# A change to a kernel

A Trainium2 kernel in raw Bass. Each change is traced through the code before it is run; then its result is given, and at the end why.

## The inputs

The reference program's inputs, by name, type and shape:

~~~text
x: float32 [3125, 128]
src: int32 [53125]
dst: int32 [53125]
edge_attr_128: float32 [53125, 128]
L0_gnn_W_fs: float32 [128, 64]
L0_gnn_b_fs: float32 [64]
L0_gnn_W_gn: float32 [128, 128]
L0_gnn_b_gn: float32 [128]
L0_gnn_W_gin: float32 [64, 128]
L0_gnn_b_gin: float32 [128]
L1_gnn_u: float32 [16, 128]
L1_gnn_W1: float32 [128, 512]
L1_gnn_b1: float32 [128]
L1_gnn_W2: float32 [128, 384]
L1_gnn_b2: float32 [128]
~~~

## The kernel

This version passes the check below. Parts that the changes do not touch are left out, as marked.

~~~python
import concourse.bass as bass
from concourse import mybir
from contextlib import ExitStack
N_NODES, N_EDGES, F, FE = 3125, 53125, 128, 64
P = 128
NT = -(-N_NODES // P)
NPAD = NT * P
TG = 4
GROUPS = [range(t, min(t + TG, NT)) for t in range(0, NT, TG)]
NG = len(GROUPS)
AHEAD = 2
CH = 512
TPC = CH // P
RING = 4
RING2 = 8
NCH = -(-N_EDGES // (CH * RING2)) * RING2
EPAD = NCH * CH
HALF = EPAD // 2
NCH1 = NCH // 2
EC = EPAD // P
TPG = TPC - 1
NSPLIT = 3
HC = EC // NCH1
EPS = 1e-5
DST_PAD = NPAD
MID = 2048
SKIP = 1 << 17
def gnn_program(nc, x, src1, src_hot, src2, dst, edge_t, w_fs, b_fs, w_gn, b_gn, w_gin, b_gin, u, w1_t, b1,
                w2_t, b2, out):
    fp32, bf16, i32, u8 = mybir.dt.float32, mybir.dt.bfloat16, mybir.dt.int32, mybir.dt.uint8
    fp16 = mybir.dt.float16
    ALU = mybir.AluOpType
    ACT = mybir.ActivationFunctionType
    with ExitStack() as ctx:
        def sb(name, shape, dt=fp32):
            return ctx.enter_context(nc.sbuf_tensor(name, shape, dt))
        def sem(name):
            return ctx.enter_context(nc.semaphore(name))
        def sems(name, n):
            return [sem(f"{name}{i}") for i in range(n)]
        p_tab = nc.dram_tensor("p_tab", (NPAD, FE), fp32).ap()
        b_tab = nc.dram_tensor("b_tab", (NPAD, F), fp32).ap()
        same_dram = nc.dram_tensor("same_dram", (1, EPAD), u8).ap()
        max_rows = nc.dram_tensor("max_rows", (HALF, 2 * FE), fp32).ap()
        seed_rows = nc.dram_tensor("seed_rows", (EPAD, F), fp32).ap()
        sum_rows = nc.dram_tensor("sum_rows", (EPAD, F), fp32).ap()
# ... lines 47 to 53 left out
        ident_bf = sb("ident_bf", [P, P], bf16)
        ident_h = sb("ident_h", [P, P], fp16)
# ... lines 56 to 71 left out
        stats = sb("stats", [P, NT, 6])
        mv = sb("mv", [P, NT, 2])
        std = sb("std", [P, NT])
        rstd = sb("rstd", [P, NT])
        shift = sb("shift", [P, NT])
        h = sb("h", [P, 2, TG, F])
        agg2_t = sb("agg2_t", [P, 2, TG, P])
        res = sb("res", [P, 2, TG, F])
        p_out = sb("p_out", [P, NT, FE])
        agg1 = p_out
        carry = sb("carry", [P, FE])
        carried = ht[:, :, 0:FE]
        agg1_t = sb("agg1_t", [FE, 2, TG, P])
        place = sb("place", [P, HALF], u8)
        same1 = place[:, :]
        ab = place[:, 0:4 * NT * 2 * F].bitcast(fp32).rearrange("p (t c) -> p t c", t=NT)
        agg2 = ab
        dst_hi = sb("dst_hi", [P, EC], bf16)
        dst_lo = sb("dst_lo", [P, EC], bf16)
        same_row = sb("same_row", [P, EC], u8)
        same2 = sb("same2", [P, EPAD], u8)
        sizes = [2 * NT * NSPLIT * FE, 2 * NT * P, 2 * 2 * NT * 2 * P, 4 * NT * FE]
        ends = [sum(sizes[:n + 1]) for n in range(len(sizes))]
        parts, node_wide, hot_src, rest = (same2[:, e - n:e].bitcast(dt)
                                           for e, n, dt in zip(ends, sizes, (bf16, fp16, bf16, fp32)))
        parts = parts.rearrange("p (t c) -> p t c", t=NT)
        node_wide = node_wide.rearrange("p (t e) -> p t e", t=NT)
        hot_src = hot_src.rearrange("p (k t h e) -> p k t h e", k=2, t=NT, h=2)
        rest = rest.rearrange("p (t f) -> p t f", t=NT)
        src_i = sb("src_i", [P, NCH1, 2], i32)
        src_m = sb("src_m", [P, 2, 2], fp16)
        row_parts = sb("row_parts", [P, 2, NSPLIT, 2, FE], bf16)
        hot_lo = sb("hot_lo", [P, 2, HC, P], bf16)
        hot_hi = sb("hot_hi", [P, 2, HC, NT], bf16)
        count = sb("count", [NT, P])
        upto = sb("upto", [NT, P])
        end_row = sb("end_row", [NT, P])
        before = sb("before", [NT, 1])
        seg_end = sb("seg_end", [P, NT])
# ... lines 111 to 133 left out
        ps = [ctx.enter_context(nc.psum_tensor(f"ps{i}", [P, 2 * CH], fp32)) for i in range(4)]
        bank = [ps[i // 2][:, (i % 2) * CH:(i % 2 + 1) * CH] for i in range(8)]
        hist = bank[4][0:NT, 0:P]
        seg_ps = bank[4][:, P:P + 2 * NT]
        before_ps = bank[4][0:NT, 2 * P:2 * P + 1]
        bias_ps = bank[5][:, 0:2 * F]
        row_ps = bank[5][:, 0:2 * NSPLIT * FE]
        src_ps = [bank[6 + k][:, 0:P].bitcast(fp16).rearrange("p (h e) -> p h e", h=2) for k in range(2)]
        x_loaded = sems("x_loaded", NG)
        w0_loaded = sem("w0_loaded")
        w12_loaded = sem("w12_loaded")
        dst_loaded = sem("dst_loaded")
        mid_loaded = sem("mid_loaded")
# ... lines 147 to 159 left out
        b_made = sem("b_made")
        a_ready = sem("a_ready")
        b_ready = sem("b_ready")
# ... lines 163 to 180 left out
        src_loaded = sem("src_loaded")
# ... lines 182 to 184 left out
        parts_ready = sem("parts_ready")
        staged = sem("staged")
        spread = sem("spread")
        hot_src_ready = sem("hot_src_ready")
        row_made = sem("row_made")
        row_split = sem("row_split")
        zeroed = sem("zeroed")
        pick1_loaded = sems("pick1_loaded", RING)
        got1 = sems("got1_", RING)
        turn = sem("turn")
        rows_t = sem("rows_t")
        hot_ready = sem("hot_ready")
        hist_added = sem("hist_added")
# ... lines 198 to 214 left out
        b_stored = sem("b_stored")
        seeded = sem("seeded")
        pick2_loaded = sems("pick2_loaded", RING2)
        got2 = sems("got2_", RING2)
# ... lines 219 to 222 left out
        summed = sem("summed")
# ... lines 224 to 233 left out
        out_prod = sem("out_prod")
        out_pre = sem("out_pre")
        out_ready = sem("out_ready")
        out_stored = sem("out_stored")
        max_rows_half = max_rows.rearrange("r (h f) -> (r h) f", h=2)
        block = ctx.enter_context(nc.Block())
        @block.sync
        def _(sp):
            x_v = x.rearrange("(t p) f -> p t f", p=P)
            def load_row(to, row, done):
                sp.dma_start(to, row.unsqueeze(0).to_broadcast([P, to.shape[-1]])).then_inc(done, 16)
            for q, g in enumerate(GROUPS):
                sp.dma_start(xs[:, g.start:g.stop, :], x_v[:, g.start:g.stop, :]).then_inc(x_loaded[q], 16)
# ... lines 247 to 249 left out
                    sp.dma_start(dst_before[:, :], dst[:, 0:EPAD].rearrange("o (p c) -> (o p) c", p=P)
                                 ).then_inc(dst_loaded, 16)
                if q == 1:
                    sp.dma_start(w0[:, 0:FE], w_fs).then_inc(w0_loaded, 16)
                    load_row(bias_p[:, :], b_fs, w0_loaded)
                    sp.dma_start(w0[:, FE:], w_gn).then_inc(w0_loaded, 16)
            sp.dma_start(src_i[:, :, :].rearrange("p g h -> p (g h)"), src_hot).then_inc(src_loaded, 16)
            seed_blocks = seed_rows.rearrange("(g p r) f -> g p (r f)", p=P, r=2 * TPC)
            def feed1(i, k):
                g = RING * i + k
                if not isinstance(i, int):
                    sp.wait_ge(got1[k], 16 * 2 * TPG * i)
                sp.dma_start(pick[:, k, 0:2 * TPG], src1[bass.ds(g, 1), :, :].rearrange("o p c -> (o p) c")
                             ).then_inc(pick1_loaded[k], 16)
            def zero1(i, k):
                g = RING * i + k
                sp.dma_start(seed_blocks[bass.ds(g, 1), :, :].rearrange("o p c -> (o p) c"), zeros[:, :]
                             ).then_inc(zeroed, 16)
# ... lines 268 to 277 left out
            for q, g in enumerate(GROUPS):
                sp.wait_ge(p_relued, q + 1)
                sp.dma_start(p_v[:, g.start:g.stop, :], p_out[:, g.start:g.stop, :]).then_inc(p_stored, 16)
            sp.dma_start(mid_i[:, :], dst[0:1, HALF:HALF + 1].to_broadcast([P, 1])).then_inc(mid_loaded, 16)
            load_row(bias_g2[:, 0, :], b_gn, w12_loaded)
            load_row(bias_g2[:, 1, :], b_gin, w12_loaded)
            load_row(bias_12[:, 0, :], b1, w12_loaded)
            load_row(bias_12[:, 1, :], b2, w12_loaded)
            sp.dma_start(wgin[:, :], w_gin).then_inc(w12_loaded, 16)
            sp.dma_start(w1[:, :, :], w1_t.rearrange("(b p) f -> p b f", p=P)).then_inc(w12_loaded, 16)
            sp.dma_start(w2[:, :, :], w2_t.rearrange("(b p) f -> p b f", p=P)).then_inc(w12_loaded, 16)
            sp.dma_start(u0[:, :], u[0:1, :].rearrange("o f -> f o"), allow_slow_non_contiguous=True).then_inc(w12_loaded, 16)
            sp.wait_ge(consts, 1)
            for k in range(RING):
# ... lines 292 to 296 left out
            for k in range(RING):
                sp.wait_ge(stored1[k], 16 * (NCH1 // RING))
            sp.dma_start(carry[:, :], max_rows[HALF - 1:HALF, 0:FE].to_broadcast([P, FE])).then_inc(carry_loaded, 16)
            b_v = b_tab.rearrange("(t p) f -> p t f", p=P)
            sp.wait_ge(row_made, NCH1)
            piece = EPAD // NG // P * P
            for q, g in enumerate(GROUPS):
                e0, e1 = q * piece, (q + 1) * piece if q + 1 < NG else EPAD
                sp.wait_ge(agg1_got[q], 16 * len(g))
                sp.dma_start(same2[:, e0:e1], same_dram[0:1, e0:e1].to_broadcast([P, e1 - e0])).then_inc(same2_loaded, 16)
                sp.wait_ge(b_ready, q + 1)
                sp.dma_start(b_v[:, g.start:g.stop, :], ab[:, g.start:g.stop, F:2 * F]).then_inc(b_stored, 16)
            seed_chunks = seed_rows.rearrange("(c p r) f -> c p (r f)", p=P, r=TPC)
            def feed2(i, k):
                c, k4 = RING2 * i + k, k % RING
                if not isinstance(i, int):
                    sp.wait_ge(got2[k], 16 * TPC * i)
                elif k < RING:
                    sp.wait_ge(got1[k], 16 * 2 * TPG * (NCH1 // RING))
                sp.dma_start(pick[:, k, 0:TPC], src2[bass.ds(c, 1), :, :].rearrange("o p c -> (o p) c")
                             ).then_inc(pick2_loaded[k], 16)
                if not isinstance(i, int) or k >= RING:
                    sp.wait_ge(summed, c - RING + 1)
                sp.dma_start(edges[:, k4, :], edge_t[bass.ds(c, 1), :, :].rearrange("o p c -> (o p) c")
                             ).then_inc(edges_loaded[k4], 16)
                if isinstance(i, int) and k == 0:
                    sp.wait_ge(seeded, 16 * NT)
                sp.dma_start(seeds[:, k4, :, :].rearrange("p r f -> p (r f)"),
                             seed_chunks[bass.ds(c, 1), :, :].rearrange("o p c -> (o p) c")
                             ).then_inc(seeds_loaded[k4], 16)
            for k in range(RING2):
                feed2(0, k)
# ... lines 329 to 338 left out
            sp.dma_start(out[N_NODES - left:, :], xs[0:left, NT - 1, :]).then_inc(out_stored, 16)
            sp.wait_ge(out_stored, 16 * (sum(g.start < N_NODES // P for g in GROUPS) + 1))
        @block.gpsimd
        def _(pool):
# ... lines 343 to 382 left out
            for k in range(RING):
                pool.wait_ge(stored1[k], 16 * (NCH1 // RING))
            for t in range(NT):
                nc.gpsimd.indirect_dma_start(
                    out=agg1[:, t, :], out_offset=None, in_=max_rows_half[:, :],
                    in_offset=bass.IndirectOffsetOnAxis(ap=max_at[:, t:t + 1], axis=0),
                ).then_inc(agg1_got[t // TG], 16)
            pool.wait_ge(zeroed, 16 * NCH1)
            for t in range(NT):
                pool.wait_ge(a_ready, t // TG + 1)
                nc.gpsimd.indirect_dma_start(
                    out=seed_rows[:, :], out_offset=bass.IndirectOffsetOnAxis(ap=seed_at[:, t:t + 1], axis=0),
                    in_=ab[:, t, 0:F], in_offset=None, bounds_check=EPAD - 1, oob_is_err=False,
                ).then_inc(seeded, 16)
            pool.wait_ge(b_stored, 16 * NG)
            pool.wait_ge(rows_t, NCH1)
            def gather2(i, k):
                c = RING2 * i + k
                pool.wait_ge(pick2_loaded[k], 16 * i + 16)
                if not isinstance(i, int):
                    pool.wait_ge(summed, c - RING2 + 1)
                pool.sem_inc(turn, 1)
                for j in range(TPC):
                    nc.gpsimd.indirect_dma_start(
                        out=rows[:, k, j, :], out_offset=None, in_=b_tab[:, :],
                        in_offset=bass.IndirectOffsetOnAxis(ap=pick[:, k, j:j + 1], axis=0),
                    ).then_inc(got2[k], 16)
            for k in range(RING2):
                gather2(0, k)
# ... lines 412 to 414 left out
            for k in range(RING):
                pool.wait_ge(stored2[k], 16 * (NCH // RING))
            pool.wait_ge(b_stored, 16 * NG)
            for t in range(NT):
                nc.gpsimd.indirect_dma_start(
                    out=agg2[:, t, 0:F], out_offset=None, in_=sum_rows[:, :],
                    in_offset=bass.IndirectOffsetOnAxis(ap=last_at[:, t:t + 1], axis=0),
                ).then_inc(agg2_got[t // TG], 16)
        @block.scalar
        def _(act):
            def norm_std(q, phase):
                n, g = phase * NG + q, GROUPS[q]
                act.wait_ge(var_done, n + 1)
                nc.scalar.activation(std[:, g.start:g.stop], mv[:, g.start:g.stop, 1], ACT.Sqrt,
                                     bias=eps[:, 0:1]).then_inc(std_done, 1)
            def relu_ht(q, phase):
                n, g = phase * NG + q, GROUPS[q]
                act.wait_ge(ht_made, n + 1)
                nc.scalar.activation(ht[:, g.start:g.stop, :].rearrange("p t f -> p (t f)"),
                                     bank[n % 2][:, 0:len(g) * P], ACT.Relu).then_inc(ht_ready, 1)
            act.wait_ge(dve_consts, 1)
            nc.scalar.activation(std[:, 0:1], eps[:, 0:1], ACT.Sqrt).then_inc(act_warm, 1)
            act.wait_ge(act_warm, 1)
            for q in range(AHEAD):
                norm_std(q, 0)
# ... lines 440 to 451 left out
            def store1(i, k):
                g = RING * i + k
                act.wait_ge(back1, g + 1)
                if not (isinstance(i, int) and i == 0):
                    act.wait_ge(stored1[k], 16 * i)
                nc.scalar.copy(back[:, k, :], bank[2 + k % 2]).then_inc(copied1, 1)
                act.wait_ge(copied1, g + 1)
                act.dma_start(max_chunks[bass.ds(g, 1), :, :].rearrange("o p c -> (o p) c"), back[:, k, :]
                              ).then_inc(stored1[k], 16)
            def split_row(i, k):
                g = RING * i + k
                act.wait_ge(row_made, g + 1)
                if not (isinstance(i, int) and g < 2):
                    act.wait_ge(rows_t, g - 1)
                nc.scalar.copy(row_parts[:, k % 2, :, :, :],
                               row_ps.rearrange("p (h s f) -> p s h f", h=2, s=NSPLIT)).then_inc(row_split, 1)
# ... lines 468 to 479 left out
            def copy_agg1(q):
                m = len(GROUPS[q])
                act.wait_ge(agg1_turned, q + 1)
                if q >= 2:
                    act.wait_ge(gin_done, q - 1)
                nc.scalar.copy(agg1_t[:, q % 2, 0:m, :].rearrange("p t f -> p (t f)"), bank[2][0:FE, 0:m * P]
                               ).then_inc(agg1_t_ready, 1)
# ... lines 487 to 489 left out
            for q, g in enumerate(GROUPS):
                relu_ht(q, 1)
                if q + AHEAD < NG:
                    copy_agg1(q + AHEAD)
                act.wait_ge(b_made, q + 1)
                nc.scalar.copy(ab[:, g.start:g.stop, F:2 * F],
                               bank[6][:, 0:len(g) * F].rearrange("p (t f) -> p t f", f=F)).then_inc(b_ready, 1)
                if q + AHEAD < NG:
                    norm_std(q + AHEAD, 1)
            sum_chunks = sum_rows.rearrange("(c p r) f -> c p (r f)", p=P, r=TPC)
            def relu2(i, k):
                c = RING2 * i + k
                act.wait_ge(pre_ready, c + 1)
                nc.scalar.activation(msg[:, k % 2, :], msg[:, k % 2, :], ACT.Relu).then_inc(relued, 1)
            def store2(i, k):
                c, k4 = RING2 * i + k, k % RING
                act.wait_ge(back2, c + 1)
                if not isinstance(i, int) or c >= RING:
                    act.wait_ge(stored2[k4], 32 * i + 16 * (k // RING))
                nc.scalar.copy(back[:, k4, :], bank[4 + k % 2]).then_inc(copied2, 1)
                act.wait_ge(copied2, c + 1)
                act.dma_start(sum_chunks[bass.ds(c, 1), :, :].rearrange("o p c -> (o p) c"), back[:, k4, :]
                              ).then_inc(stored2[k4], 16)
            for k in range(RING2):
                relu2(0, k)
                if k > 0:
                    store2(0, k - 1)
            with act.Fori(1, NCH // RING2) as i:
                for k in range(RING2):
                    relu2(i, k)
                    store2(i if k else i - 1, (k - 1) % RING2)
            store2(NCH // RING2 - 1, RING2 - 1)
            for q, g in enumerate(GROUPS):
                m = len(g)
                act.wait_ge(agg2_turned, q + 1)
                if q >= 2:
                    act.wait_ge(out_prod, q - 1)
                nc.scalar.copy(agg2_t[:, q % 2, 0:m, :].rearrange("p t f -> p (t f)"), bank[7][:, 0:m * P]
                               ).then_inc(agg2_t_ready, 1)
        @block.vector
        def _(dve):
# ... lines 531 to 533 left out
            dve.wait_ge(iota_ready, 1)
            nc.vector.tensor_scalar(node_m[:, :], node_i[:, :], MID, None, ALU.subtract).then_inc(node_m_ready, 1)
            def norm_stats(q, phase):
                n, g = phase * NG + q, GROUPS[q]
                for t in g:
                    last = nc.vector.bn_stats(stats[:, t, :], xs[:, t, :])
                last.then_inc(stats_done, 1)
                dve.wait_ge(stats_done, n + 1)
                for t in g:
                    last = nc.vector.bn_aggr(mv[:, t, :], stats[:, t, :])
                last.then_inc(var_done, 1)
            def norm_scale(q, phase):
                n, g = phase * NG + q, GROUPS[q]
                g0, g1 = g.start, g.stop
                dve.wait_ge(std_done, n + 1)
                nc.vector.reciprocal(rstd[:, g0:g1], std[:, g0:g1]).then_inc(rstd_done, 1)
                dve.wait_ge(rstd_done, n + 1)
                nc.vector.scalar_tensor_tensor(out=shift[:, g0:g1], in0=mv[:, g0:g1, 0], scalar=-1.0,
                                               in1=rstd[:, g0:g1], op0=ALU.mult, op1=ALU.mult
                                               ).then_inc(norm_ready, 1)
            def make_p(q):
                g = GROUPS[q]
                m = len(g)
                dve.wait_ge(p_made, q + 1)
                nc.vector.tensor_tensor(p_out[:, g.start:g.stop, :],
                                        bank[2 + q % 2][:, 0:m * FE].rearrange("p (t f) -> p t f", f=FE),
                                        bias_p[:, :].unsqueeze(1).to_broadcast([P, m, FE]), ALU.add).then_inc(p_pre, 1)
                dve.wait_ge(p_pre, q + 1)
                nc.vector.tensor_scalar_max(p_out[:, g.start:g.stop, :], p_out[:, g.start:g.stop, :], 0.0
                                            ).then_inc(p_relued, 1)
# ... lines 564 to 566 left out
            dve.wait_ge(dst_loaded, 32)
            nc.vector.tensor_tensor(same_row[:, :], dst_now[:, :], dst_before[:, :], ALU.is_equal).then_inc(same_made, 1)
            for q in range(NG):
                norm_scale(q, 0)
# ... lines 571 to 579 left out
            nc.vector.tensor_copy(ident_bf[:, :], ident[:, :])
            nc.vector.tensor_copy(ident_h[:, :], ident[:, :]).then_inc(idents_ready, 1)
            def stage(i, k):
                g = RING * i + k
                if not (isinstance(i, int) and g < 2):
                    dve.wait_ge(spread, g - 1)
                nc.vector.tensor_scalar(src_m[:, k % 2, :], src_i[:, bass.ds(g, 1), :].rearrange("p o h -> p (o h)"),
                                        MID, None, ALU.subtract).then_inc(staged, 1)
            dve.wait_ge(src_loaded, 16)
            stage(0, 0)
            stage(0, 1)
            dve.wait_ge(hi_made, 1)
            nc.vector.tensor_tensor(rest[:, :, :], p_out[:, :, :], parts[:, :, 0:FE], ALU.subtract).then_inc(rest_made, 1)
            for q, g in enumerate(GROUPS):
                dve.wait_ge(g_made, q + 1)
# ... lines 595 to 601 left out
            nc.vector.tensor_scalar(dst_hi_i[:, :], dst_now[:, :], 7, None, ALU.arith_shift_right)
            nc.vector.tensor_scalar(dst_lo_i[:, :], dst_now[:, :], P - 1, None, ALU.bitwise_and).then_inc(split_dst, 1)
            dve.wait_ge(split_dst, 1)
            nc.vector.tensor_copy(dst_hi[:, :], dst_hi_i[:, :])
# ... lines 606 to 613 left out
            dve.wait_ge(w12_loaded, 16 * 8)
            nc.vector.tensor_copy(u0_wide[:, :], u0[:, 0:1].to_broadcast([P, P])).then_inc(u0_ready, 1)
            nc.vector.tensor_tensor(bias_g[:, :], bias_g2[:, 0, :], bias_g2[:, 1, :], ALU.add).then_inc(bias_ready, 1)
            dve.wait_ge(bias_ready, 1)
# ... lines 618 to 623 left out
            def hots(i, k):
                g = RING * i + k
                dve.wait_ge(spread, g + 1)
                if not (isinstance(i, int) and g < 2):
                    dve.wait_ge(row_made, g - 1)
                nc.vector.tensor_tensor(hot_src[:, k % 2, :, :, :],
                                        src_ps[k % 2].unsqueeze(1).to_broadcast([P, NT, 2, P]),
                                        node_wide[:, :, :].unsqueeze(2).to_broadcast([P, NT, 2, P]), ALU.is_equal
                                        ).then_inc(hot_src_ready, 1)
# ... lines 633 to 673 left out
            def link(ins):
                step[0] += 1
                ins.then_inc(seg_step, 1)
                dve.wait_ge(seg_step, step[0])
# ... lines 678 to 703 left out
            def nlink(ins):
                nstep[0] += 1
                ins.then_inc(node_step, 1)
                dve.wait_ge(node_step, nstep[0])
            def clean_agg1(q):
                g0, g1 = GROUPS[q].start, GROUPS[q].stop
                dve.wait_ge(agg1_got[q], 16 * (g1 - g0))
                nlink(nc.vector.tensor_tensor(agg1[:, g0:g1, :], agg1[:, g0:g1, :],
                                              filled[:, g0:g1].unsqueeze(2).to_broadcast([P, g1 - g0, FE]), ALU.mult))
                nc.vector.tensor_tensor(agg1[:, g0:g1, :], agg1[:, g0:g1, :], carried[:, g0:g1, :], ALU.max
                                        ).then_inc(agg1_ready, 1)
            def add_gin(q):
                g0, g1 = GROUPS[q].start, GROUPS[q].stop
                dve.wait_ge(gin_done, q + 1)
                nc.vector.tensor_tensor(xs[:, g0:g1, :], xs[:, g0:g1, :],
                                        bank[3][:, 0:(g1 - g0) * F].rearrange("p (t f) -> p t f", f=F), ALU.add
                                        ).then_inc(x1_ready, 1)
                dve.wait_ge(x1_ready, q + 1)
            def norm(q):
                n = NG + q
                norm_scale(q, 1)
                dve.wait_ge(norm_ready, n + 1)
                dve.wait_ge(ht_made, n - 1)
                for j, t in enumerate(GROUPS[q]):
                    last = nc.vector.tensor_scalar(h[:, n % 2, j, :], xs[:, t, :], rstd[:, t:t + 1], shift[:, t:t + 1],
                                                   ALU.mult, ALU.add)
                last.then_inc(h_ready, 1)
# ... lines 731 to 746 left out
                                        bias_a[:, :].unsqueeze(1).to_broadcast([P, g1 - g0, F]), ALU.add
                                        ).then_inc(a_ready, 1)
                if q + AHEAD < NG:
                    norm(q + AHEAD)
            def fill2(i, k):
                c = RING2 * i + k
                peeled = isinstance(i, int)
                dve.wait_ge(seeds_t, c + 1)
                if not peeled or k > 0:
                    dve.wait_ge(filled2, c)
                nc.vector.tensor_tensor_scan(fill[:, k % 2, :], same2[:, bass.ds(CH * c, CH)], bank[k % 2],
                                             fill[:, (k + 1) % 2, CH - 1:CH], ALU.mult, ALU.add
                                             ).then_inc(filled2, 1)
            def join2(i, k):
                c = RING2 * i + k
                peeled = isinstance(i, int)
                dve.wait_ge(summed, c + 1)
                dve.wait_ge(filled2, c + 1)
                if not peeled or k >= 2:
                    dve.wait_ge(scanned2, c - 1)
                nc.vector.tensor_tensor(msg[:, k % 2, :], fill[:, k % 2, :], bank[2 + k % 2], ALU.add
                                        ).then_inc(pre_ready, 1)
            def scan2(i, k):
                c = RING2 * i + k
                peeled = isinstance(i, int) and i == 0
                dve.wait_ge(relued, c + 1)
                if not peeled or k > 0:
                    dve.wait_ge(scanned2, c)
                if not peeled or k >= 2:
                    dve.wait_ge(back2, c - 1)
                nc.vector.tensor_tensor_scan(scan[:, k % 2, :], same2[:, bass.ds(CH * c, CH)], msg[:, k % 2, :],
                                             scan[:, (k + 1) % 2, CH - 1:CH], ALU.mult, ALU.add
                                             ).then_inc(scanned2, 1)
            dve.wait_ge(same2_loaded, 16 * NG)
            for k in range(RING2):
                fill2(0, k)
                if k > 0:
                    scan2(0, k - 1)
                join2(0, k)
            with dve.Fori(1, NCH // RING2) as i:
                for k in range(RING2):
                    fill2(i, k)
                    scan2(i if k else i - 1, (k - 1) % RING2)
                    join2(i, k)
            scan2(NCH // RING2 - 1, RING2 - 1)
            def clean_agg2(q):
                g0, g1 = GROUPS[q].start, GROUPS[q].stop
                dve.wait_ge(agg2_got[q], 16 * (g1 - g0))
                nc.vector.tensor_tensor(agg2[:, g0:g1, 0:F], agg2[:, g0:g1, 0:F],
                                        filled[:, g0:g1].unsqueeze(2).to_broadcast([P, g1 - g0, F]), ALU.mult
                                        ).then_inc(agg2_ready, 1)
            clean_agg2(0)
            for q in range(NG):
# ... lines 800 to 804 left out
                nc.vector.tensor_tensor(res[:, q % 2, 0:m, :],
                                        bank[q][:, 0:m * F].rearrange("p (t f) -> p t f", f=F),
                                        bias_y[:, :].unsqueeze(1).to_broadcast([P, m, F]), ALU.add).then_inc(out_pre, 1)
                dve.wait_ge(out_pre, q + 1)
                nc.vector.scalar_tensor_tensor(out=xs[:, g0:g1, :].rearrange("p t f -> p (t f)"),
# ... lines 810 to 813 left out
        def _(pe):
            def turn_h(q, phase):
                n = phase * NG + q
                pe.wait_ge(h_ready, n + 1)
                if n >= 2:
                    pe.wait_ge(ht_ready, n - 1)
                for j in range(len(GROUPS[q])):
                    last = nc.tensor.transpose(bank[n % 2][:, j * P:(j + 1) * P], h[:, n % 2, j, :], ident[:, :])
                last.then_inc(ht_made, 1)
            def times(to, q, weights, made, stop=True):
                w = weights.shape[-1]
                for j, t in enumerate(GROUPS[q]):
                    last = nc.tensor.matmul(to[:, j * w:(j + 1) * w], ht[:, t, :], weights, start=True, stop=stop)
                last.then_inc(made, 1)
# ... lines 828 to 846 left out
            def spread_src(i, k):
                g = RING * i + k
                pe.wait_ge(staged, g + 1)
                if not (isinstance(i, int) and g < 2):
                    pe.wait_ge(hot_src_ready, g - 1)
                for half in range(2):
                    last = nc.tensor.transpose(src_ps[k % 2][:, half, :],
                                               src_m[:, k % 2, half:half + 1].to_broadcast([P, P]), ident_h[:, :])
                last.then_inc(spread, 1)
            def make_rows(i, k):
                g = RING * i + k
                pe.wait_ge(hot_src_ready, g + 1)
                if not (isinstance(i, int) and g < 1):
                    pe.wait_ge(row_split, g)
                for half in range(2):
                    for t in range(NT):
                        last = nc.tensor.matmul(row_ps[:, half * NSPLIT * FE:(half + 1) * NSPLIT * FE],
                                                hot_src[:, k % 2, t, half, :], parts[:, t, :],
                                                start=(t == 0), stop=(t == NT - 1))
                last.then_inc(row_made, 1)
# ... lines 867 to 917 left out
            def turn_agg1(q):
                pe.wait_ge(agg1_ready, q + 1)
                if q > 0:
                    pe.wait_ge(agg1_t_ready, q)
                for j, t in enumerate(GROUPS[q]):
                    last = nc.tensor.transpose(bank[2][0:FE, j * P:(j + 1) * P], agg1[:, t, :], ident[:, :])
                last.then_inc(agg1_turned, 1)
            def gin(q):
                pe.wait_ge(agg1_t_ready, q + 1)
                if q > 0:
                    pe.wait_ge(x1_ready, q)
                for j in range(len(GROUPS[q])):
                    last = nc.tensor.matmul(bank[3][:, j * F:(j + 1) * F], agg1_t[:, q % 2, j, :], wgin[:, :],
                                            start=True, stop=True)
                last.then_inc(gin_done, 1)
# ... lines 933 to 935 left out
            for q in range(NG):
# ... lines 937 to 940 left out
                if q > 0:
                    pe.wait_ge(b_ready, q)
                times(bank[6], q, w1[:, 1, :], b_made)
                if q + AHEAD < NG:
                    gin(q + AHEAD)
                if q > 0:
                    pe.wait_ge(a_ready, q)
                times(bank[5], q, w1[:, 0, :], a_made)
            pe.wait_ge(x1_ready, NG)
            pe.wait_ge(ht_ready, 2 * NG)
            def front2(i, k):
                c, k4 = RING2 * i + k, k % RING
                peeled = isinstance(i, int)
                pe.wait_ge(seeds_loaded[k4], 32 * i + 16 * (k // RING) + 16)
                if not peeled or k >= 2:
                    pe.wait_ge(filled2, c - 1)
                for j in range(TPC):
                    last = nc.tensor.transpose(bank[k % 2][:, j::TPC], seeds[:, k4, j, :], ident[:, :])
                last.then_inc(seeds_t, 1)
                pe.wait_ge(edges_loaded[k4], 32 * i + 16 * (k // RING) + 16)
                if not peeled or k >= 2:
                    pe.wait_ge(pre_ready, c - 1)
                nc.tensor.matmul(bank[2 + k % 2], w1[:, 2, :], edges[:, k4, :], start=True, stop=False)
                pe.wait_ge(got2[k], 16 * TPC * (i + 1))
                for j in range(TPC):
                    last = nc.tensor.matmul(bank[2 + k % 2][:, j * P:(j + 1) * P], rows[:, k, j, :], ident[:, :],
                                            start=False, stop=(j == TPC - 1))
                last.then_inc(summed, 1)
            def back_2(i, k):
                c = RING2 * i + k
                peeled = isinstance(i, int) and i == 0
                pe.wait_ge(scanned2, c + 1)
                if not peeled or k >= 2:
                    pe.wait_ge(copied2, c - 1)
                for j in range(TPC):
                    last = nc.tensor.transpose(bank[4 + k % 2][:, j * P:(j + 1) * P], scan[:, k % 2, j::TPC],
                                               ident[:, :])
                last.then_inc(back2, 1)
            for k in range(RING2):
                front2(0, k)
                if k > 0:
                    back_2(0, k - 1)
            with pe.Fori(1, NCH // RING2) as i:
                for k in range(RING2):
                    front2(i, k)
                    back_2(i if k else i - 1, (k - 1) % RING2)
            back_2(NCH // RING2 - 1, RING2 - 1)
            pe.wait_ge(pre_ready, NCH)
            pe.wait_ge(copied2, NCH)
            for q in range(NG):
                for j, t in enumerate(GROUPS[q]):
                    nc.tensor.matmul(bank[q][:, j * F:(j + 1) * F], ht[:, t, :], w2[:, 0, :], start=(j == 0), stop=False)
            def turn_agg2(q):
                pe.wait_ge(agg2_ready, q + 1)
                if q > 0:
                    pe.wait_ge(agg2_t_ready, q)
                for j, t in enumerate(GROUPS[q]):
                    last = nc.tensor.transpose(bank[7][:, j * P:(j + 1) * P], agg2[:, t, 0:F], ident[:, :])
                last.then_inc(agg2_turned, 1)
# ... lines 1000 to 1006 left out
def kernel(x, src, dst, edge_attr_128, L0_gnn_W_fs, L0_gnn_b_fs, L0_gnn_W_gn, L0_gnn_b_gn, L0_gnn_W_gin,
# ... lines 1008 to 1011 left out
    x, src, dst, e = (np.asarray(a) for a in (x, src, dst, edge_attr_128))
    src_pad = np.concatenate([src, np.zeros(EPAD - N_EDGES, src.dtype)])
    e_pad = np.concatenate([e, np.zeros((EPAD - N_EDGES, F), e.dtype)])
    arrays = {
        "x": np.concatenate([x, np.zeros((NPAD - N_NODES, F), x.dtype)]),
        "src1": src_pad.reshape(2, NCH1, TPC, P).transpose(1, 3, 2, 0)[:, :, :TPG, :].reshape(NCH1, P, 2 * TPG),
        "src_hot": src_pad.reshape(2, NCH1, TPC, P)[:, :, TPG, :].transpose(2, 1, 0).reshape(P, 2 * NCH1),
        "src2": src_pad.reshape(NCH, TPC, P).transpose(0, 2, 1),
        "dst": np.concatenate([np.full(1, -1, dst.dtype), dst, np.full(EPAD - N_EDGES, DST_PAD, dst.dtype)])[None, :],
        "edge_t": e_pad.reshape(NCH, CH, F).transpose(0, 2, 1),
        "w_fs": L0_gnn_W_fs, "b_fs": L0_gnn_b_fs, "w_gn": L0_gnn_W_gn, "b_gn": L0_gnn_b_gn,
        "w_gin": L0_gnn_W_gin, "b_gin": L0_gnn_b_gin, "u": L1_gnn_u, "w1_t": np.asarray(L1_gnn_W1).T,
        "b1": L1_gnn_b1, "w2_t": np.asarray(L1_gnn_W2).T, "b2": L1_gnn_b2,
    }
    arrays = {"in_" + name: np.ascontiguousarray(a) for name, a in arrays.items()}
    nc = bacc.Bacc("TRN2", target_bir_lowering=False, num_devices=1)
    ins = [nc.dram_tensor(name, a.shape, mybir.dt.from_np(a.dtype), kind="ExternalInput").ap()
           for name, a in arrays.items()]
    out = nc.dram_tensor("out", (N_NODES, F), mybir.dt.float32, kind="ExternalOutput").ap()
# ... lines 1031 to 1034 left out
~~~

## The check

Each version is built for the chip and then run in the instruction-level simulator with its race detector on. The run must end, and the outputs must be finite and agree with the reference within bounds. A version can fail by a data race, a semaphore race, a deadlock, NaN or inf, wrong values, a read of memory that it has not written, or a refusal by the build. The simulator fills memory that was never written with NaN and refuses most reads of bytes that still belong to an earlier tile.

## Change 1, to the kernel above

~~~diff
--- before.py
+++ after.py
@@ -20,12 +20,14 @@
 EC = EPAD // P
 TPG = TPC - 1
 NSPLIT = 3
+QUARTERS = [range(NT * n // RING, NT * (n + 1) // RING) for n in range(RING)]
+NHOT = NCH // RING - 1
 HC = EC // NCH1
 EPS = 1e-5
 DST_PAD = NPAD
 MID = 2048
 SKIP = 1 << 17
-def gnn_program(nc, x, src1, src_hot, src2, dst, edge_t, w_fs, b_fs, w_gn, b_gn, w_gin, b_gin, u, w1_t, b1,
+def gnn_program(nc, x, src1, src_hot1, src2, src_hot2, dst, edge_t, w_fs, b_fs, w_gn, b_gn, w_gin, b_gin, u, w1_t, b1,
                 w2_t, b2, out):
     fp32, bf16, i32, u8 = mybir.dt.float32, mybir.dt.bfloat16, mybir.dt.int32, mybir.dt.uint8
     fp16 = mybir.dt.float16
@@ -75,8 +77,11 @@
         rstd = sb("rstd", [P, NT])
         shift = sb("shift", [P, NT])
         h = sb("h", [P, 2, TG, F])
-        agg2_t = sb("agg2_t", [P, 2, TG, P])
-        res = sb("res", [P, 2, TG, F])
+        agg2_t = sb("agg2_t", [P, 2, 2, TG, P])
+        res = agg2_t[:, 1, :, :, :]
+        node_wide = agg2_t[:, :, :, :, :].rearrange("p a k t e -> p (a k t e)").bitcast(fp16)[:, 0:NT * P]
+        node_wide = node_wide.rearrange("p (t e) -> p t e", t=NT)
+        agg2_t = agg2_t[:, 0, :, :, :]
         p_out = sb("p_out", [P, NT, FE])
         agg1 = p_out
         carry = sb("carry", [P, FE])
@@ -86,21 +91,25 @@
         same1 = place[:, :]
         ab = place[:, 0:4 * NT * 2 * F].bitcast(fp32).rearrange("p (t c) -> p t c", t=NT)
         agg2 = ab
+        b_parts = place[:, 0:4 * NT * 2 * F].bitcast(bf16).rearrange("p (t c) -> p t c", t=NT)
+        hot_src2 = p_out[:, :, :].rearrange("p t f -> p (t f)").bitcast(bf16).rearrange("p (t e) -> p t e", t=NT)
         dst_hi = sb("dst_hi", [P, EC], bf16)
         dst_lo = sb("dst_lo", [P, EC], bf16)
         same_row = sb("same_row", [P, EC], u8)
         same2 = sb("same2", [P, EPAD], u8)
-        sizes = [2 * NT * NSPLIT * FE, 2 * NT * P, 2 * 2 * NT * 2 * P, 4 * NT * FE]
+        sizes = [2 * NT * NSPLIT * FE, 2 * 2 * NT * 2 * P, 4 * NT * FE]
         ends = [sum(sizes[:n + 1]) for n in range(len(sizes))]
-        parts, node_wide, hot_src, rest = (same2[:, e - n:e].bitcast(dt)
-                                           for e, n, dt in zip(ends, sizes, (bf16, fp16, bf16, fp32)))
+        parts, hot_src, rest = (same2[:, e - n:e].bitcast(dt)
+                                           for e, n, dt in zip(ends, sizes, (bf16, bf16, fp32)))
         parts = parts.rearrange("p (t c) -> p t c", t=NT)
-        node_wide = node_wide.rearrange("p (t e) -> p t e", t=NT)
         hot_src = hot_src.rearrange("p (k t h e) -> p k t h e", k=2, t=NT, h=2)
         rest = rest.rearrange("p (t f) -> p t f", t=NT)
         src_i = sb("src_i", [P, NCH1, 2], i32)
         src_m = sb("src_m", [P, 2, 2], fp16)
         row_parts = sb("row_parts", [P, 2, NSPLIT, 2, FE], bf16)
+        row_parts2 = row_parts[:, 0, :, :, :].rearrange("p s h f -> p s (h f)")
+        src_i2 = sb("src_i2", [P, NHOT], i32)
+        src_m2 = sb("src_m2", [P, 1], fp16)
         hot_lo = sb("hot_lo", [P, 2, HC, P], bf16)
         hot_hi = sb("hot_hi", [P, 2, HC, NT], bf16)
         count = sb("count", [NT, P])
@@ -137,6 +146,8 @@
         seg_ps = bank[4][:, P:P + 2 * NT]
         before_ps = bank[4][0:NT, 2 * P:2 * P + 1]
         bias_ps = bank[5][:, 0:2 * F]
+        src_ps2 = bank[6][:, 0:P // 2].bitcast(fp16)
+        row_ps2 = bank[7][:, 0:NSPLIT * F]
         row_ps = bank[5][:, 0:2 * NSPLIT * FE]
         src_ps = [bank[6 + k][:, 0:P].bitcast(fp16).rearrange("p (h e) -> p h e", h=2) for k in range(2)]
         x_loaded = sems("x_loaded", NG)
@@ -188,6 +199,15 @@
         hot_src_ready = sem("hot_src_ready")
         row_made = sem("row_made")
         row_split = sem("row_split")
+        b_hi_made = sem("b_hi_made")
+        b_rest_made = sem("b_rest_made")
+        b_mid_made = sem("b_mid_made")
+        b_parts_ready = sem("b_parts_ready")
+        staged2 = sem("staged2")
+        spread2 = sem("spread2")
+        hot2_ready = sem("hot2_ready")
+        quarter_done = sem("quarter_done")
+        row2_split = sem("row2_split")
         zeroed = sem("zeroed")
         pick1_loaded = sems("pick1_loaded", RING)
         got1 = sems("got1_", RING)
@@ -237,6 +257,8 @@
         out_stored = sem("out_stored")
         max_rows_half = max_rows.rearrange("r (h f) -> (r h) f", h=2)
         block = ctx.enter_context(nc.Block())
+        def gathers2(k):
+            return (TPC - 1, int(k == 0)) if k % RING == 0 else (TPC, 0)
         @block.sync
         def _(sp):
             x_v = x.rearrange("(t p) f -> p t f", p=P)
@@ -253,7 +275,8 @@
                     sp.dma_start(w0[:, 0:FE], w_fs).then_inc(w0_loaded, 16)
                     load_row(bias_p[:, :], b_fs, w0_loaded)
                     sp.dma_start(w0[:, FE:], w_gn).then_inc(w0_loaded, 16)
-            sp.dma_start(src_i[:, :, :].rearrange("p g h -> p (g h)"), src_hot).then_inc(src_loaded, 16)
+            sp.dma_start(src_i[:, :, :].rearrange("p g h -> p (g h)"), src_hot1).then_inc(src_loaded, 16)
+            sp.dma_start(src_i2[:, :], src_hot2).then_inc(src_loaded, 16)
             seed_blocks = seed_rows.rearrange("(g p r) f -> g p (r f)", p=P, r=2 * TPC)
             def feed1(i, k):
                 g = RING * i + k
@@ -310,7 +333,8 @@
             def feed2(i, k):
                 c, k4 = RING2 * i + k, k % RING
                 if not isinstance(i, int):
-                    sp.wait_ge(got2[k], 16 * TPC * i)
+                    each, more = gathers2(k)
+                    sp.wait_ge(got2[k], 16 * (each * i + more))
                 elif k < RING:
                     sp.wait_ge(got1[k], 16 * 2 * TPG * (NCH1 // RING))
                 sp.dma_start(pick[:, k, 0:TPC], src2[bass.ds(c, 1), :, :].rearrange("o p c -> (o p) c")
@@ -402,7 +426,8 @@
                 if not isinstance(i, int):
                     pool.wait_ge(summed, c - RING2 + 1)
                 pool.sem_inc(turn, 1)
-                for j in range(TPC):
+                each, more = gathers2(k)
+                for j in range(each + more if isinstance(i, int) else each):
                     nc.gpsimd.indirect_dma_start(
                         out=rows[:, k, j, :], out_offset=None, in_=b_tab[:, :],
                         in_offset=bass.IndirectOffsetOnAxis(ap=pick[:, k, j:j + 1], axis=0),
@@ -504,20 +529,38 @@
             def store2(i, k):
                 c, k4 = RING2 * i + k, k % RING
                 act.wait_ge(back2, c + 1)
-                if not isinstance(i, int) or c >= RING:
+                if not (isinstance(i, int) and c < RING):
                     act.wait_ge(stored2[k4], 32 * i + 16 * (k // RING))
                 nc.scalar.copy(back[:, k4, :], bank[4 + k % 2]).then_inc(copied2, 1)
                 act.wait_ge(copied2, c + 1)
                 act.dma_start(sum_chunks[bass.ds(c, 1), :, :].rearrange("o p c -> (o p) c"), back[:, k4, :]
                               ).then_inc(stored2[k4], 16)
+            def split_row2(i, k):
+                pe_rows = 2 * i + k // RING
+                act.wait_ge(quarter_done, RING * (pe_rows + 1))
+                if not (isinstance(i, int) and i == 0):
+                    act.wait_ge(summed, RING * pe_rows + 1)
+                nc.scalar.copy(row_parts2.rearrange("p s f -> p (s f)"), row_ps2).then_inc(row2_split, 1)
+            def finish2(i, k, last=False):
+                if k % RING == RING - 1 and not (last and k >= RING):
+                    split_row2(i, k)
+                relu2(i, k)
+                if not (isinstance(i, int) and i == 0 and k == 0):
+                    store2(i if k else i - 1, (k - 1) % RING2)
+            act.wait_ge(b_ready, NG)
+            act.wait_ge(seeded, 16 * NT)
+            for q, g in enumerate(GROUPS):
+                nc.scalar.copy(b_parts[:, g.start:g.stop, 0:F], ab[:, g.start:g.stop, F:]).then_inc(b_hi_made, 1)
+            for q, g in enumerate(GROUPS):
+                act.wait_ge(b_rest_made, q + 1)
+                nc.scalar.copy(b_parts[:, g.start:g.stop, F:2 * F], h[:, q % 2, 0:len(g), :]).then_inc(b_mid_made, 1)
             for k in range(RING2):
-                relu2(0, k)
-                if k > 0:
-                    store2(0, k - 1)
-            with act.Fori(1, NCH // RING2) as i:
+                finish2(0, k)
+            with act.Fori(1, NCH // RING2 - 1) as i:
                 for k in range(RING2):
-                    relu2(i, k)
-                    store2(i if k else i - 1, (k - 1) % RING2)
+                    finish2(i, k)
+            for k in range(RING2):
+                finish2(NCH // RING2 - 1, k, last=True)
             store2(NCH // RING2 - 1, RING2 - 1)
             for q, g in enumerate(GROUPS):
                 m = len(g)
@@ -585,7 +628,7 @@
                     dve.wait_ge(spread, g - 1)
                 nc.vector.tensor_scalar(src_m[:, k % 2, :], src_i[:, bass.ds(g, 1), :].rearrange("p o h -> p (o h)"),
                                         MID, None, ALU.subtract).then_inc(staged, 1)
-            dve.wait_ge(src_loaded, 16)
+            dve.wait_ge(src_loaded, 32)
             stage(0, 0)
             stage(0, 1)
             dve.wait_ge(hi_made, 1)
@@ -750,7 +793,7 @@
                     norm(q + AHEAD)
             def fill2(i, k):
                 c = RING2 * i + k
-                peeled = isinstance(i, int)
+                peeled = isinstance(i, int) and i == 0
                 dve.wait_ge(seeds_t, c + 1)
                 if not peeled or k > 0:
                     dve.wait_ge(filled2, c)
@@ -759,7 +802,7 @@
                                              ).then_inc(filled2, 1)
             def join2(i, k):
                 c = RING2 * i + k
-                peeled = isinstance(i, int)
+                peeled = isinstance(i, int) and i == 0
                 dve.wait_ge(summed, c + 1)
                 dve.wait_ge(filled2, c + 1)
                 if not peeled or k >= 2:
@@ -777,17 +820,55 @@
                 nc.vector.tensor_tensor_scan(scan[:, k % 2, :], same2[:, bass.ds(CH * c, CH)], msg[:, k % 2, :],
                                              scan[:, (k + 1) % 2, CH - 1:CH], ALU.mult, ALU.add
                                              ).then_inc(scanned2, 1)
+            def stage2(n):
+                if not (isinstance(n, int) and n == 0):
+                    dve.wait_ge(spread2, n)
+                nc.vector.tensor_scalar(src_m2[:, :], src_i2[:, bass.ds(n, 1)], MID, None, ALU.subtract
+                                        ).then_inc(staged2, 1)
+            def hots2(i, k):
+                c, g = RING2 * i + k, QUARTERS[k % RING]
+                dve.wait_ge(spread2, 2 * i + k // RING + 1)
+                if not (isinstance(i, int) and c < RING):
+                    dve.wait_ge(quarter_done, c - RING + 1)
+                nc.vector.tensor_tensor(hot_src2[:, g.start:g.stop, :],
+                                        src_ps2.unsqueeze(1).to_broadcast([P, len(g), P]),
+                                        node_wide[:, g.start:g.stop, :], ALU.is_equal).then_inc(hot2_ready, 1)
+            def work2(i, k, last=False):
+                fill2(i, k)
+                if not (isinstance(i, int) and i == 0 and k == 0):
+                    scan2(i if k else i - 1, (k - 1) % RING2)
+                join2(i, k)
+                if not (last and k + 2 >= RING):
+                    hots2(i + (k + 2) // RING2, (k + 2) % RING2)
+                if k % RING == 0 and not last:
+                    stage2(2 * i + k // RING + 1)
+            stage2(0)
+            for q in range(NG + 1):
+                if q < NG:
+                    g0, g1 = GROUPS[q].start, GROUPS[q].stop
+                    dve.wait_ge(b_hi_made, q + 1)
+                    if q >= 2:
+                        dve.wait_ge(b_parts_ready, q - 1)
+                    nc.vector.tensor_tensor(h[:, q % 2, 0:g1 - g0, :], ab[:, g0:g1, F:], b_parts[:, g0:g1, 0:F],
+                                            ALU.subtract).then_inc(b_rest_made, 1)
+                if q == 0:
+                    dve.wait_ge(b_stored, 16 * NG)
+                if q > 0:
+                    g0, g1 = GROUPS[q - 1].start, GROUPS[q - 1].stop
+                    dve.wait_ge(b_mid_made, q)
+                    dve.wait_ge(b_rest_made, min(q + 1, NG))
+                    nc.vector.tensor_tensor(b_parts[:, g0:g1, 2 * F:3 * F], h[:, (q - 1) % 2, 0:g1 - g0, :],
+                                            b_parts[:, g0:g1, F:2 * F], ALU.subtract).then_inc(b_parts_ready, 1)
+            hots2(0, 0)
+            hots2(0, 1)
             dve.wait_ge(same2_loaded, 16 * NG)
             for k in range(RING2):
-                fill2(0, k)
-                if k > 0:
-                    scan2(0, k - 1)
-                join2(0, k)
-            with dve.Fori(1, NCH // RING2) as i:
+                work2(0, k)
+            with dve.Fori(1, NCH // RING2 - 1) as i:
                 for k in range(RING2):
-                    fill2(i, k)
-                    scan2(i if k else i - 1, (k - 1) % RING2)
-                    join2(i, k)
+                    work2(i, k)
+            for k in range(RING2):
+                work2(NCH // RING2 - 1, k, last=True)
             scan2(NCH // RING2 - 1, RING2 - 1)
             def clean_agg2(q):
                 g0, g1 = GROUPS[q].start, GROUPS[q].stop
@@ -950,7 +1031,8 @@
             pe.wait_ge(ht_ready, 2 * NG)
             def front2(i, k):
                 c, k4 = RING2 * i + k, k % RING
-                peeled = isinstance(i, int)
+                peeled = isinstance(i, int) and i == 0
+                hot = k4 == 0 and not (peeled and k == 0)
                 pe.wait_ge(seeds_loaded[k4], 32 * i + 16 * (k // RING) + 16)
                 if not peeled or k >= 2:
                     pe.wait_ge(filled2, c - 1)
@@ -961,10 +1043,16 @@
                 if not peeled or k >= 2:
                     pe.wait_ge(pre_ready, c - 1)
                 nc.tensor.matmul(bank[2 + k % 2], w1[:, 2, :], edges[:, k4, :], start=True, stop=False)
-                pe.wait_ge(got2[k], 16 * TPC * (i + 1))
-                for j in range(TPC):
+                each, more = gathers2(k)
+                pe.wait_ge(got2[k], 16 * (each * (i + 1) + more))
+                for j in range(TPG if hot else TPC):
                     last = nc.tensor.matmul(bank[2 + k % 2][:, j * P:(j + 1) * P], rows[:, k, j, :], ident[:, :],
                                             start=False, stop=(j == TPC - 1))
+                if hot:
+                    pe.wait_ge(row2_split, 2 * i + k // RING)
+                    for part in range(NSPLIT):
+                        last = nc.tensor.matmul(bank[2 + k % 2][:, TPG * P:], row_parts2[:, part, :], ident_bf[:, :],
+                                                start=False, stop=(part == NSPLIT - 1))
                 last.then_inc(summed, 1)
             def back_2(i, k):
                 c = RING2 * i + k
@@ -976,14 +1064,38 @@
                     last = nc.tensor.transpose(bank[4 + k % 2][:, j * P:(j + 1) * P], scan[:, k % 2, j::TPC],
                                                ident[:, :])
                 last.then_inc(back2, 1)
+            def spread2_src(n):
+                pe.wait_ge(staged2, n + 1)
+                if not (isinstance(n, int) and n == 0):
+                    pe.wait_ge(hot2_ready, RING * n)
+                nc.tensor.transpose(src_ps2, src_m2[:, 0:1].to_broadcast([P, P]), ident_h[:, :]).then_inc(spread2, 1)
+            def quarter2(i, k):
+                c = RING2 * i + k
+                pe.wait_ge(hot2_ready, c + 1)
+                if k % RING == 0 and not (isinstance(i, int) and c == 0):
+                    pe.wait_ge(row2_split, 2 * i + k // RING)
+                for t in QUARTERS[k % RING]:
+                    last = nc.tensor.matmul(row_ps2, hot_src2[:, t, :], b_parts[:, t, 0:NSPLIT * F],
+                                            start=(t == 0), stop=(t == NT - 1))
+                last.then_inc(quarter_done, 1)
+            def work2(i, k, last=False):
+                front2(i, k)
+                if k % RING == 2 and not last:
+                    spread2_src(2 * i + k // RING + 1)
+                if not (last and k >= RING):
+                    quarter2(i, k)
+                if not (isinstance(i, int) and i == 0 and k == 0):
+                    back_2(i if k else i - 1, (k - 1) % RING2)
+            pe.wait_ge(b_ready, NG)
+            spread2_src(0)
+            pe.wait_ge(b_parts_ready, NG)
             for k in range(RING2):
-                front2(0, k)
-                if k > 0:
-                    back_2(0, k - 1)
-            with pe.Fori(1, NCH // RING2) as i:
+                work2(0, k)
+            with pe.Fori(1, NCH // RING2 - 1) as i:
                 for k in range(RING2):
-                    front2(i, k)
-                    back_2(i if k else i - 1, (k - 1) % RING2)
+                    work2(i, k)
+            for k in range(RING2):
+                work2(NCH // RING2 - 1, k, last=True)
             back_2(NCH // RING2 - 1, RING2 - 1)
             pe.wait_ge(pre_ready, NCH)
             pe.wait_ge(copied2, NCH)
@@ -1015,8 +1127,9 @@
     arrays = {
         "x": np.concatenate([x, np.zeros((NPAD - N_NODES, F), x.dtype)]),
         "src1": src_pad.reshape(2, NCH1, TPC, P).transpose(1, 3, 2, 0)[:, :, :TPG, :].reshape(NCH1, P, 2 * TPG),
-        "src_hot": src_pad.reshape(2, NCH1, TPC, P)[:, :, TPG, :].transpose(2, 1, 0).reshape(P, 2 * NCH1),
+        "src_hot1": src_pad.reshape(2, NCH1, TPC, P)[:, :, TPG, :].transpose(2, 1, 0).reshape(P, 2 * NCH1),
         "src2": src_pad.reshape(NCH, TPC, P).transpose(0, 2, 1),
+        "src_hot2": src_pad.reshape(NCH, TPC, P)[RING::RING, TPG, :].T,
         "dst": np.concatenate([np.full(1, -1, dst.dtype), dst, np.full(EPAD - N_EDGES, DST_PAD, dst.dtype)])[None, :],
         "edge_t": e_pad.reshape(NCH, CH, F).transpose(0, 2, 1),
         "w_fs": L0_gnn_W_fs, "b_fs": L0_gnn_b_fs, "w_gn": L0_gnn_W_gn, "b_gn": L0_gnn_b_gn,
~~~

### Trace

1. Hunks in order.
- Constants: QUARTERS and NHOT are added.
- Arguments: src_hot becomes src_hot1, and src_hot2 is added.
- agg2_t and res become halves of one [P,2,2,TG,P] tensor. node_wide moves from same2 onto it.
- b_parts aliases place/ab, hot_src2 aliases p_out/agg1, and row_parts2 aliases row_parts slot 0. src_i2 and src_m2 are new.
- PSUM: src_ps2 is in bank 6 and row_ps2 in bank 7. There are nine new semaphores, and src_loaded now reaches 32.
- SP and Pool: got2 counts go through gathers2.
- ACT: split_row2, finish2 and the b_hi/b_mid copies.
- DVE: stage2, hots2, work2, the splitting loop and narrower `peeled` tests.
- PE: hot front2, spread2_src, quarter2, work2.
- Host: the src_hot2 array.

2. Constants. NT=25, NG=7, NCH=104, EPAD=53248, NHOT=25. QUARTERS are 0-5, 6-11, 12-17 and 18-24. The Fori runs i=1..11 on ACT, DVE and PE, with i=12 peeled. In bytes per partition, agg2_t plus res was 4096+4096 and is now 8192. node_wide needs 25*128*2=6400, so it fits. same2 holds 9600+25600+6400=41600 of 53248, with rest starting at 35200, a multiple of 4. New space is 100+2 bytes before padding, which is small.

3. Is src_hot2 matched to its use? `[RING::RING, TPG, :]` takes chunks 4,8,...,100, 25 of them, and .T gives (128,25). front2 at chunk 4m waits for row2_split m, which is row index m-1, whose source is chunk 4m. It fills columns 384:512, the j=3 block. The dictionary order x, src1, src_hot1, src2, src_hot2, dst matches the signature. DVE waits src_loaded 32, the full total of two loads, so neither load can stand in for the other.

4. Gather counts. k=0: four gathers on trip 0, three after. After trip i the total is 3(i+1)+1, which is PE's wait; SP's wait before trip i is 3i+1. k=4: three each trip, PE waits 3(i+1). Other k: four. front2(0,0) is not hot and uses all four; front2(0,4) is hot and reads rows 0..2 only. No unwritten row is read. The Pool Fori is left out; the printed gather2 handles a symbolic i.

5. b_parts bytes. Each t has 1024 bytes: A in 0-511, B in 512-1023. High is 0-255, mid 256-511, low 512-767. Can high or mid overwrite A while the seed scatter still reads it? ACT waits `seeded, 16 * NT` first. Can low overwrite B while b_tab is being stored? DVE waits `b_stored, 16 * NG` at q=0, before any low write. Low of group q-1 also comes after b_hi_made for it and after b_rest_made reached min(q+1,7), so both readers of that B are done.

6. The h buffer. First trip: h slot 0 was last read by PE's turn_h. b_hi_made follows ACT's `b_ready, NG`, and b_ready 7 follows times(bank[6],6), later on PE than turn_h. At q=2 slot 0 is rewritten: iteration q=1 waited b_mid_made 1 (ACT's read of slot 0), and `b_parts_ready, q - 1` covers DVE's own read. Last trip q=7 waits b_mid_made 7 and b_rest_made 7. PE then waits b_parts_ready 7, which carries all ACT and DVE writes.

7. hot_src2 over agg1: could turn_agg1 still read it? add_gin waits gin_done, and gin follows turn_agg1 through agg1_t_ready, so reads ended before hots2(0,0). In the loop, hots2(c) waits quarter_done c-3, meaning quarter2(c-4) on the same slice finished. node_wide is overwritten only by final agg2_t/res writes; agg2_ready comes from DVE after all its hots2.

8. Banks. The Trainium skill's PSUM page says two engines on one bank and quadrant at once collide. Bank 6: spread2_src(0) waits b_ready 7; later spread2_src(n) waits hot2_ready 4n, and DVE reads only after spread2 n+1. Bank 7: ACT reads after quarter_done 4(n+1), and quarter2 at k%4==0 waits row2_split, for example 1 at c=4 and 24 at c=96. row_ps2 spans 384 fp32, inside one bank. The group t=0..24 starts once and nothing else writes bank 7 meanwhile, so its written bits survive. Final bank[6] and bank[7] use follows pre_ready 104 and copied2 104.

9. row_parts2: split_row2(0,7) skips the summed wait though front2(0,4) reads row 0. Is this a race? Its wait quarter_done 8 comes from quarter2(0,7), issued after front2(0,4). The Trainium skill's TensorE page says matmuls start and complete in program order, so the read is done. Its first write, after quarter_done 4, likewise follows all phase 1 PE reads. front2(12,4) waits row2_split 25, and no later split overwrites row 24.

10. src_m2 has one slot: stage2(n) waits spread2 n, PE's read of row n-1. DVE stages 0..24: at i=11,k=4, n=24. PE spreads 0..24: at i=11,k=6, n=24. DVE hots: two up front, then c+2 up to (12,3), total 100. PE quarters: 104-4=100. ACT splits: 24 through i=11, plus k=3 of i=12, giving 25. All totals agree.

11. Deadlock around m=1. PE: front2(2), then spread2_src(1) waits staged2 2 (DVE at c=0, needing spread2 1) and hot2_ready 4 (hots2(3), DVE at c=1). DVE at c=2 runs join2(2), which front2(2) has fed, then hots2(4) waits spread2 2 and quarter_done 1. PE quarter2(3) needs hot2_ready 4, already there. ACT split_row2(0,3) waits quarter_done 4 before relu2(3), while quarter2(3) needs only front2(3). PE back_2(2) needs scan2(2), fed by relu2(2), which ACT did earlier. Then front2(4) gets row2_split 1. A middle trip m=12 has the same offsets: quarter2(47) needs hots2(47), issued at DVE c=45. At i=12, DVE drops hots from k=2 and PE drops quarters from k=4, and nothing waits beyond 100. No cycle appears. In the preamble, ACT and DVE alternate b_hi, rest, mid, low without waiting backwards.

12. Do the `peeled` edits matter? With i=12 an int, the old test would drop the filled2 and scanned2 waits at k=0,1. `isinstance(i, int) and i == 0` keeps them. scan2(11,7), store2(11,7) and back_2(11,7) keep their waits: stored2[3] 32*11+16=368 is chunks 3,7,...,91, 23 stores, all that slot 3 had issued.

13. Values. src_ps2[p,e]=src[e]-2048 lies within -2048..1151, exact in fp16, compared to node_wide. The three bf16 parts of b pass exactly through fp32 PSUM and back to bf16, then ident_bf adds each into [F,edge] columns with start=False after the whole-bank start. Padded nodes carry finite values times 0. Operands are legal: one PSUM input for hots2, bf16 pairs for matmul, an fp16 transpose into aligned fp16 pairs, no Pool access to PSUM.

14. agg2 gather writes bytes 0-511 of ab after every stored2, which follows back_2 for all chunks and so the last quarter2. Closed.

15. Weighing: no fault follows from the printed lines. The riskiest access is b_parts written over ab, closed by `act.wait_ge(seeded, 16 * NT)` and `dve.wait_ge(b_stored, 16 * NG)`. Next is split_row2(0,7), closed by quarter_done 8 with PE order. The remaining risk is in unseen lines and semaphore or space totals. The forecast is a pass.

Verdict before the run: it passes the check (chance of passing: 85 in 100).

### Result

The version passed the check.

## Why change 1 passed

A near version failed with a data race:

~~~text
RaceCondition: Single-core race (core 0)
READ(place) without proper synchronization with prior op WRITE(place) which is Activation instruction #202, but this READ is only synchronized with Activation instructions through #201.
Prior Instruction I-1370 : ACT TensorCopy wait:S[b_made]>=7 out=[dt.float32@place_set+6272:[[6656, 128], [1, 128]]] in=[dt.float32@ps3_set:[[1024, 128], [1, 128]]]  update:S[b_ready]++1
Current Instruction I-1378 : ACT TensorCopy out=[dt.bfloat16@place_set+12288:[[13312, 128], [1, 128]]] in=[dt.float32@place_set+6272:[[6656, 128], [1, 128]]]  update:S[b_hi_made]++1
  Fi
~~~

From that version to this one:

~~~diff
--- before.py
+++ after.py
@@ -548,4 +548,5 @@
                 if not (isinstance(i, int) and i == 0 and k == 0):
                     store2(i if k else i - 1, (k - 1) % RING2)
+            act.wait_ge(b_ready, NG)
             act.wait_ge(seeded, 16 * NT)
             for q, g in enumerate(GROUPS):
@@ -847,4 +848,6 @@
                     g0, g1 = GROUPS[q].start, GROUPS[q].stop
                     dve.wait_ge(b_hi_made, q + 1)
+                    if q >= 2:
+                        dve.wait_ge(b_parts_ready, q - 1)
                     nc.vector.tensor_tensor(h[:, q % 2, 0:g1 - g0, :], ab[:, g0:g1, F:], b_parts[:, g0:g1, 0:F],
                                             ALU.subtract).then_inc(b_rest_made, 1)
~~~

The place where this could most easily break is ACT reading its own output. `nc.scalar.copy(ab[:, g.start:g.stop, F:2 * F], ...)` writes B, and soon afterwards `nc.scalar.copy(b_parts[:, g.start:g.stop, 0:F], ab[:, g.start:g.stop, F:])` reads it on the same engine. `act.wait_ge(b_ready, NG)` keeps it right, since b_ready reaches 7 only when the last B copy has completed.

The near version lacked that line. It also lacked `dve.wait_ge(b_parts_ready, q - 1)`, which guards DVE's reuse of h and has no part in this message. The message names the pair: I-1370 writes `place` at fp32 offset 6272 (24*256 + 128, so t=24, group 6), and I-1378 reads the same offset into bf16 offset 12288 (24*512). ACT was synchronized only through #201, while the write is #202. `act.wait_ge(seeded, 16 * NT)` does not help: the scatters wait on a_ready, which DVE raises, so nothing in them follows b_ready 7.

The deciding rule is that, off TensorE, issue order on one engine does not make a written value visible to a later read. The race detector holds ACT to it in this message. The Trainium skill's VectorE page measures it on trn2 for consecutive DVE ops, and for a ScalarE accumulator output used as the next op's scale. There one intervening DVE op removed it. Here six copies stand between, so harm on a chip is unclear and not run.

The trace in hindsight. The forecast was right. Steps 5 to 11 decided it, by closing the overwrites of `ab`, h, hot_src2, row_parts2 and the banks. Recounts agree: 41600 bytes, 100 hots, 100 quarters, 25 splits, 368 = 16*23. The gap is ACT's own read after write on B. Step 6 uses `b_ready, NG` only to order PE's turn_h, and step 15 credits `seeded` and `b_stored` for `b_parts` over `ab`, so the ACT wait that the near version lacked is never given its real role. Step 6 does give the other missing wait, `b_parts_ready, q - 1`, its role; no run shown tests that wait alone. The pass settles, for the simulator, the doubts about semaphore totals and space. Step 4 leaves the Pool loop to unprinted lines.

To carry over. When a new phase makes an engine read a buffer that the same engine wrote in the previous phase, find the wait or explicit drain that shows that engine's last write of it complete, for the last group too; a wait on other consumers of the buffer's other half does not by itself cover it.
